# A change to a kernel

A Trainium2 kernel in raw Bass. Each change is traced through the code before it is run; then its result is given, and at the end why.

## The inputs

From the reference program:

~~~python
kernel_name = 'mk_macaron_d1_jaxref_r4_0ed17a'
~~~

The reference program's inputs, by name, type and shape:

~~~text
L0_attn_x: float32 [4, 1024, 512]
L0_attn_W_in: float32 [2048, 512]
L0_attn_conv_w: float32 [1024, 4]
L0_attn_conv_b: float32 [1024]
L0_attn_Wx: float32 [160, 1024]
L0_attn_dt_ln_w: float32 [128]
L0_attn_b_ln_w: float32 [16]
L0_attn_c_ln_w: float32 [16]
L0_attn_Wdt: float32 [1024, 128]
L0_attn_dt_bias: float32 [1024]
L0_attn_A: float32 [1024, 16]
L0_attn_D: float32 [1024]
L0_attn_Wout: float32 [512, 1024]
L0_ffn_gate_w: float32 [1408, 512]
L0_ffn_up_w: float32 [1408, 512]
L0_ffn_down_w: float32 [512, 1408]
L0_ffn_gate_s: float32 [1408]
L0_ffn_up_s: float32 [1408]
L0_ffn_down_s: float32 [512]
~~~

## The kernel

This version passes the check below. Parts that the changes do not touch are left out, as marked.

~~~python
from contextlib import ExitStack
import numpy as np
import concourse.bass as bass
from concourse import mybir
P = 128
TC = 512
NCH = 8
H = 512
NI = 8
N = 16
J = 11
R = 128
HALO = 3
SLOTS = 3
DWELL = 12.0
LAG = 3
CUT = 4
ROUND = ("ffn1", "prep_in", "post", "prep_dt", "ffn2")
NT = 2
RANK = {"z": {}, "l": dict(pe=0, act=0, dve=0, pool=0), "c": dict(act=1, dve=1, pool=1),
        "m": dict(pe=1, act=1, dve=1, pool=1), "d": dict(act=2, dve=2, pool=2),
        "t": dict(pe=0, dve=3, act=3), "s": dict(act=4, dve=4, pool=4)}
GU, DN, WIN, WO = 0, 2 * J, 3 * J, 3 * J + 16
NPIECE = 3 * J + 16 + 8
EPS = 1e-5
F32 = mybir.dt.float32
F32R = mybir.dt.float32r
ALU = mybir.AluOpType
ACT = mybir.ActivationFunctionType
C_GS, C_US, C_DS, C_CW, C_CB, C_DTB, C_D, C_A = 0, 11, 22, 26, 58, 66, 74, 82
C_TLN = 210
NCONST = 211
class Counter:
    def __init__(self, handle):
        self.handle = handle
        self.n = 0
    def up(self, by):
        self.n += by
        return (self, self.n)
def span(eng, n, block):
    if eng == "pe":
        return 0.107 if block else max(n, 64) / 2400.0
    if eng == "act":
        return 0.22 + n / 1200.0
    if eng == "dve":
        return 0.12 + n / 960.0
    return 0.12 + n / 460.0
class Thread:
    def __init__(self, rank, streams, counter, name, engines):
        self.rank = rank
        self.streams = streams
        self.c = {e: counter(f"{name}_{e}") for e in engines}
    def put(self, eng, key, waits, fn, sem, time, table=None):
        waits = [w for w in waits if w is not None]
        self.streams.setdefault((eng, key), (self.rank, []))[1].append((waits, fn, sem, time, table))
    def op(self, eng, fn, *waits, n=TC, table=None):
        done = self.c[eng].up(1)
        self.put(eng, id(self), waits, fn, (self.c[eng], 1), span(eng, n, False), table)
        return done
    def matmul(self, fn, *waits, n=TC, block=False, last=False):
        done = self.c["pe"].up(1) if last else None
        self.put("pe", id(self), waits, fn, (self.c["pe"], 1) if last else None, span("pe", n, block))
        return done
    def dma(self, counter, out, in_, *waits):
        done = counter.up(16)
        size = 4
        for d in out.shape:
            size *= d
        self.put("sp", id(counter), waits, lambda e: e.dma_start(out, in_), (counter, 16), size / 370e3)
        return done
def merge(streams, start):
# ... lines 72 to 74 left out
    table = [None]
    switched = [0.0]
    dma = [0.0]
# ... lines 78 to 84 left out
    while left:
        best = None
        for eng, those in by_engine.items():
            free = clock.get(eng, 0.0)
            for rank, k in those:
                items = streams[k][1]
                h = heads[k]
                if h == len(items):
                    continue
                waits, _, _, _, tab = items[h]
                at = free
                for c, v in waits:
                    if v <= start.get(c, 0):
                        continue
# ... lines 99 to 102 left out
                else:
# ... lines 104 to 107 left out
                    if best is None or cost < best[0]:
                        best = (cost, at, eng, k)
        assert best is not None, "the streams wait for each other"
        _, at, eng, k = best
        waits, fn, sem, time, tab = streams[k][1][heads[k]]
        heads[k] += 1
        left -= 1
        order.setdefault(eng, []).append((waits, fn, sem, at))
        if eng == "sp":
            clock[eng] = at + 0.06
# ... lines 118 to 134 left out
def play(eng, items, passed):
    for waits, fn, sem, _ in items:
        for counter, value in waits:
            if passed.get(counter, 0) < value:
                passed[counter] = value
                eng.wait_ge(counter.handle, value)
        ins = fn(eng)
        if sem is not None:
            ins.then_inc(sem[0].handle, sem[1])
def macaron(nc, x_in, wp_in, wx_in, wdt_in, const_in, lnw_in, ds_in, ident_in, out):
    ctx = ExitStack()
    with ctx:
        def sb(name, shape, dt=F32):
            return ctx.enter_context(nc.sbuf_tensor(name, shape, dt))
        counters = []
        def counter(name):
            counters.append(Counter(ctx.enter_context(nc.semaphore(name))))
            return counters[-1]
        def dram(name, shape, dt=F32):
            return nc.dram_tensor(name, shape, dt).ap()
        wsp = dram("wsp", [NPIECE, P, 2, 512])
        xn_d = [dram(f"xn{s}_d", [NCH * TC, H]) for s in range(3)]
        x2_d = dram("x2_d", [NCH * TC, H])
        x3_d = dram("x3_d", [NCH * TC, H])
        u_d = dram("u_d", [NCH, NI, P, TC])
        sg_d = dram("sg_d", [NCH, NI, P, TC])
        xd_d = dram("xd_d", [NCH, NI, P, TC])
        dl_d = dram("dl_d", [NCH, NI, P, TC])
        du_d = dram("du_d", [NCH, NI, P, TC])
        b_d = dram("b_d", [NCH, N, TC])
        y_d = dram("y_d", [NCH * TC, NI * P])
        wring = sb("wring", [P, SLOTS, 2, 512], F32R)
        wxs = sb("wxs", [P, 2, NI, R + 2 * N], F32R)
        wdts = sb("wdts", [P, 2, NI * P], F32R)
        xnb = sb("xnb", [P, 4, H])
        xT = sb("xT", [P, 2, 4, TC], F32R)
        act = sb("act", [P, 2, J, TC], F32R)
        th = sb("th", [P, 2, TC])
        aa = sb("aa", [P, 3, TC])
        hd = sb("hd", [P, 3, TC])
        tb = sb("tb", [P, 8, TC])
        hb = sb("hb", [P, 2, TC + 4])
        ssb = sb("ssb", [P, 4, R + 2 * N])
        ssq = sb("ssq", [P, 4, 3])
        rr = sb("rr", [P, 4, 3])
        bn = sb("bn", [P, 4, 32])
        bT = sb("bT", [P, P])
        st = sb("st", [P, 4, 6])
        mv = sb("mv", [P, 4, 2])
        ve = sb("ve", [P, 4])
        rs = sb("rs", [P, 4])
        mhalf = sb("mhalf", [P, 12])
        hsave = sb("hsave", [P, NI, 4])
        cst = sb("cst", [P, NCONST])
        csh = sb("csh", [P, 11 + 11 + 4 + 40])
        lnw = sb("lnw", [P, 2 * N])
        ident = sb("ident", [P, P])
        losum = sb("losum", [P, WIN])
        lored = sb("lored", [P, 4])
        flag = sb("flag", [1, 1])
        sp3 = sb("sp3", [P, 5, TC])
        dls = sb("dls", [P, 4, TC])
        dus = sb("dus", [P, 4, TC])
        bring = sb("bring", [P, 2, TC])
        sbuf = sb("sbuf", [P, 3, 4, TC])
        acc = sb("acc", [P, 4, 512])
        dsb = sb("dsb", [P, H])
        carry = sb("carry", [P, N, NI])
        cT = sb("cT", [P, 4, 4, N])
        pm = [ctx.enter_context(nc.psum_tensor(f"pm{i}", [P, 512], F32)) for i in range(6 - NT)]
        pa = [ctx.enter_context(nc.psum_tensor(f"pa{i}", [P, 512], F32)) for i in range(2)]
        pt = [ctx.enter_context(nc.psum_tensor(f"pt{i}", [P, 512], F32)) for i in range(NT)]
        streams = {}
        ENG = ("act", "dve", "pool", "pe")
        Z = Thread(RANK["z"], streams, counter, "z", ENG)
        M = Thread(RANK["m"], streams, counter, "m", ENG)
        L = Thread(RANK["l"], streams, counter, "l", ENG)
        D = Thread(RANK["d"], streams, counter, "d", ENG)
        S = Thread(RANK["s"], streams, counter, "s", ENG)
        T = Thread(RANK["t"], streams, counter, "t", ENG)
        C = Thread(RANK["c"], streams, counter, "c", ENG)
        threads = (Z, M, L, D, S, T, C)
        def ld(name, n=1):
            return [counter(f"{name}{i}") for i in range(n)]
        l_const, l_w, l_wst = ld("l_const"), ld("l_w", SLOTS), ld("l_wst", 4)
        l_xn, l_x, st_x, st_xn = ld("l_xn")[0], ld("l_x")[0], ld("st_x")[0], ld("st_xn")[0]
        st_u, st_g, st_dl, l_u = ld("st_u", 2), ld("st_g", 2), ld("st_dl", 2), ld("l_u", 2)
        st_b, l_y, l_g = ld("st_b")[0], ld("l_y", 4), ld("l_g", 3)
        l_dl, l_du, l_b, st_y = ld("l_dl", 4), ld("l_du", 4), ld("l_b", 2), ld("st_y", 2)
        st_xd, l_xd, l_ud, st_du = ld("st_xd", 3), ld("l_xd", 2), ld("l_ud", 2), ld("st_du", 2)
        stores = []
        def col(i, n=1):
            return cst[:, i:i + n]
        H_GS, H_US, H_DS, H_CW, H_CB = 0, 11, 22, 26, 58
        hc = lambda i: csh[:, i:i + 1]
        c0 = l_const[0]
        for dst, src in ((cst[:, :], const_in), (ident[:, :], ident_in),
# ... lines 232 to 236 left out
        Z.op("dve", lambda e: e.tensor_tensor(csh[:, 11:22], csh[:, 0:11], col(C_US, 11), ALU.mult), t_h1)
        t_dsb = Z.op("dve", lambda e: e.tensor_scalar(dsb[:, :], dsb[:, :], 0.5, None, ALU.mult))
        t_csh = Z.op("dve", lambda e: e.tensor_scalar(csh[:, 22:66], col(C_DS, 44), 0.5, None, ALU.mult))
        def stats(tt, t_x):
            t = L.op("dve", lambda e: e.bn_stats(st[:, tt, :], tb[:, 4 + tt, :]), t_x)
            return L.op("dve", lambda e: e.bn_aggr(mv[:, tt, :], st[:, tt, :]), t, n=16)
        def normalise(free, ln_out, s, c, t_mv):
            t = L.op("dve", lambda e: e.tensor_scalar(ve[:, :], mv[:, :, 1], EPS, None, ALU.add), t_mv, n=16)
            t = L.op("pool", lambda e: e.tensor_tensor(rs[:, :], ve[:, :], mhalf[:, 0:4], ALU.pow), t, t_half, n=900)
            for tt in range(4):
                t_xn = L.op("dve", lambda e, tt=tt: e.tensor_scalar(
                    tb[:, tt, :], tb[:, 4 + tt, :], mv[:, tt, 0:1], rs[:, tt:tt + 1],
                    ALU.subtract, ALU.mult), t, *free.get("tb0", ()), n=TC // 2)
            dst = xn_d[s][c * TC:(c + 1) * TC, :].rearrange("(t p) h -> p t h", p=P)
            ln_out[s, c] = L.dma(st_xn, dst, tb[:, 0:4, :], t_xn)
            free["tb0"] = (ln_out[s, c],)
            free["tb4"] = free.get("tb4", ()) + (t_xn,)
            return t_xn
        def pre_norm(free, ln_out, c):
            t = M.dma(l_x, tb[:, 4:8, :], x_in[c * TC:(c + 1) * TC, :].rearrange("(t p) h -> p t h", p=P),
                      *free.get("tb4", ()))
            for tt in range(4):
                t_mv = stats(tt, t)
            free["tb4"] = ()
            normalise(free, ln_out, 0, c, t_mv)
# ... lines 262 to 285 left out
            def load_raw(n):
                raw_tok[n] = Z.dma(l_raw[n % 4], sbuf[:, 0, n % 4, :], wp_in[n], raw_free[n % 4])
# ... lines 288 to 321 left out
        def build(light):
# ... lines 323 to 341 left out
            def piece(n):
                k = ring_pos[1]
                assert plan[k][0] == n, (k, plan[k], n)
                while ring_pos[0] < min(k + SLOTS, len(plan)):
                    if ring_pos[0] >= SLOTS and ring_pos[0] - SLOTS >= k:
                        break
                    ring_load()
                ring_pos[1] += 1
                return k % SLOTS, ring_tok[k]
            def release(slot, tok):
                t_slot_free[slot] = tok
            bank_n = [0]
            bank_free = [()] * (6 - NT)
            def bank():
                b = bank_n[0] % (6 - NT)
                bank_n[0] += 1
                return b, bank_free[b]
            PARTS = ((0, 0), (0, 1), (1, 0))
            HALF = ((0, 0), (0, 1))
            def mm(b, lhs, rhs, nk, n, waits, pairs=PARTS):
                total = len(pairs) * nk
                i = 0
                for pw, px in pairs:
                    for k in range(nk):
                        i += 1
                        f = lambda e, pw=pw, px=px, k=k, first=(i == 1), end=(i == total): e.matmul(
                            pm[b][:, 0:n], lhs(pw, k), rhs(px, k), start=first, stop=end)
                        t = M.matmul(f, *(waits if i == 1 else ()), n=n, last=(i == total))
                return t
            def turn(b, blocks, waits):
                for i, (dst, src) in enumerate(blocks):
                    f = lambda e, dst=dst, src=src: e.matmul(dst, src, ident[:, :], is_transpose=True,
                                                             start=True, stop=True)
                    w = tuple(waits) if i == 0 else ()
                    t = M.matmul(f, *w, block=True, last=(i == len(blocks) - 1))
                return t
            free = {}
            def freed(name):
                return free.get(name, ())
            def split(b_or_src, hi, lo, t_src, hi_eng="act", lo_eng="dve", waits=()):
                t_hi = M.op(hi_eng, lambda e: e.activation(hi, b_or_src, ACT.Copy), t_src, *waits)
                t_lo = M.op(lo_eng, lambda e: e.tensor_tensor(lo, b_or_src, hi, ALU.subtract), t_hi)
                return t_hi, t_lo
            def load_xn(s, c, ready):
                src = xn_d[s][c * TC:(c + 1) * TC, :].rearrange("(t p) h -> p t h", p=P)
                return M.dma(l_xn, xnb[:, :, :], src, *freed("xnb"), *ready)
            def make_xT(t_in, src=xnb):
                toks = []
                for k in range(4):
                    b, w = bank()
                    t = turn(b, [(pm[b][:, t * P:(t + 1) * P], src[:, t, k * P:(k + 1) * P])
                                 for t in range(4)], (t_in, *w))
                    t_hi, t_lo = split(pm[b][:, :], xT[:, 0, k, :], xT[:, 1, k, :], t, waits=freed("xT"))
                    bank_free[b] = (t_hi, t_lo)
                    toks += [t_hi, t_lo]
# ... lines 397 to 404 left out
            free.update(first_free)
            def tail(nk, first_piece, scale, t_act, x_src, x_dst, s, c, last_out=False):
                t_x = M.dma(l_x, tb[:, 4:8, :], x_src[c * TC:(c + 1) * TC, :].rearrange("(t p) h -> p t h", p=P),
                            *freed("tb4"), *x_ready.get((id(x_src), c), ()))
# ... lines 409 to 455 left out
            def ffn(first, c):
                s_in, s_out = (0, 1) if first else (2, None)
                t_xT = make_xT(xn_tok.pop((s_in, c)))
                prefetch()
                a_tok = []
                for j in range(J):
                    r, q = j % 3, j % 2
                    slot, t_w = piece(GU + 2 * j)
                    b, w = bank()
                    t = gemm(b, slot, t_w, w, t_xT, 0 if light else None)
                    t_th = M.op("act", lambda e, b=b, q=q, j=j: e.activation(
                        th[:, q, :], pm[b][:, :], ACT.Tanh, scale=hc(H_GS + j)), t, *freed(("th", q)), table="tanh")
                    t_a = M.op("dve", lambda e, b=b, r=r, q=q: e.scalar_tensor_tensor(
                        aa[:, r, :], th[:, q, :], 1.0, pm[b][:, :], ALU.add, ALU.mult), t_th, *freed(("aa", r)))
                    free["th", q] = (t_a,)
                    bank_free[b] = (t_a,)
                    if not light:
                        slot, t_w = piece(GU + 2 * j + 1)
                    b, w = bank()
                    t = gemm(b, slot, t_w, w, t_xT, 1 if light else None)
                    t_h = M.op("dve", lambda e, b=b, r=r, j=j: e.scalar_tensor_tensor(
                        hd[:, r, :], aa[:, r, :], hc(H_US + j), pm[b][:, :], ALU.mult, ALU.mult),
                        t, t_a, *freed(("hd", r)))
                    bank_free[b] = (t_h,)
                    free["aa", r] = (t_h,)
                    t_hi, t_lo = split(hd[:, r, :], act[:, 0, j, :], act[:, 1, j, :], t_h, lo_eng="pool", waits=freed("act"))
                    free["hd", r] = (t_hi, t_lo)
                    a_tok.append((t_hi, t_lo))
                free["xT"] = (t,)
                if first:
                    tail(J, DN, None, a_tok, x_in, x2_d, 1, c)
                else:
                    tail(J, DN, None, a_tok, x3_d, out, None, c, last_out=True)
            def gemm(b, slot, t_w, w, t_xT, half=None):
                t = mm(b, lambda p, k: wring[:, slot, p if half is None else half, k * P:(k + 1) * P],
                       lambda p, k: xT[:, p, k, :], 4, TC, (t_w, *w, *t_xT), PARTS if half is None else HALF)
                if half != 0:
                    release(slot, t)
                return t
# ... lines 495 to 497 left out
            def prep_in(c):
# ... lines 499 to 503 left out
                prefetch(0 if c == 0 else 1)
                u_tok, g_tok = [], []
                for i in range(NI):
                    r = i % 2
                    slot, t_w = piece(WIN + i)
                    b, w = bank()
                    t = gemm(b, slot, t_w, w, t_xT)
                    t_h = M.op("act", lambda e, b=b, r=r: e.activation(
                        hb[:, r, HALO:HALO + TC], pm[b][:, :], ACT.Copy), t, *freed(("hb", r)))
                    bank_free[b] = (t_h,)
                    if even:
                        t_halo = C.op("dve", lambda e, r=r: e.memset(hb[:, r, 0:HALO], 0.0), *freed(("hb", r)), n=1)
                        hs_tok[i] = C.op("dve", lambda e, r=r, i=i: e.tensor_copy(
                            hsave[:, i, 0:HALO], hb[:, r, TC:TC + HALO]), t_h, n=1)
                    else:
                        t_halo = C.op("dve", lambda e, r=r, i=i: e.tensor_copy(
                            hb[:, r, 0:HALO], hsave[:, i, 0:HALO]), t_h, hs_tok[i], *freed(("hb", r)), n=1)
                    cw = lambda k, i=i: hc(H_CW + 4 * i + k)
                    t_c = C.op("dve", lambda e, r=r, i=i, cw=cw: e.tensor_scalar(
                        aa[:, r, :], hb[:, r, 0:TC], cw(0), hc(H_CB + i), ALU.mult, ALU.add),
                        t_h, t_halo, *freed(("aa", r)), n=350)
                    for k in range(1, 4):
                        t_c = C.op("dve", lambda e, r=r, k=k, cw=cw: e.scalar_tensor_tensor(
                            aa[:, r, :], hb[:, r, k:k + TC], cw(k), aa[:, r, :], ALU.mult, ALU.add), t_c)
                    free["hb", r] = (t_c, hs_tok[i])
                    t_th = C.op("act", lambda e, r=r: e.activation(th[:, 0, :], aa[:, r, :], ACT.Tanh),
                                t_c, *freed(("th", 0)), table="tanh")
                    t_u = C.op("dve", lambda e, r=r: e.scalar_tensor_tensor(
                        hd[:, r, :], th[:, 0, :], 1.0, aa[:, r, :], ALU.add, ALU.mult), t_th, *freed(("hd", r)))
                    free["th", 0] = free["aa", r] = (t_u,)
                    t_hi = C.op("act", lambda e, r=r, i=i: e.activation(act[:, 0, i, :], hd[:, r, :], ACT.Copy),
                                t_u, *freed("act"))
                    t_lo = C.op("pool", lambda e, r=r, i=i: e.tensor_tensor(
                        act[:, 1, i, :], hd[:, r, :], act[:, 0, i, :], ALU.subtract), t_hi)
                    t_st = C.dma(st_u[r], u_d[c, i], hd[:, r, :], t_u)
                    u_tok.append(t_st)
                    free["hd", r] = (t_hi, t_lo, t_st)
                    slot, t_w = piece(WIN + NI + i)
                    b, w = bank()
                    t = gemm(b, slot, t_w, w, t_xT)
# ... lines 544 to 574 left out
                for tt in range(4):
                    L.op("dve", lambda e, tt=tt: e.tensor_scalar(
                        ssb[:, tt, 0:R], ssb[:, tt, 0:R], rr[:, tt, 0:1], None, ALU.mult), t_rr, n=R)
                    L.op("dve", lambda e, tt=tt: e.scalar_tensor_tensor(
                        bn[:, tt, 0:N], ssb[:, tt, R:R + N], rr[:, tt, 1:2], lnw[:, 0:N], ALU.mult, ALU.mult),
                        *freed("bn"), n=N)
                    t_ct = L.op("dve", lambda e, tt=tt: e.scalar_tensor_tensor(
                        cT[:, c % 4, tt, :], ssb[:, tt, R + N:R + 2 * N], rr[:, tt, 2:3], lnw[:, N:2 * N],
                        ALU.mult, ALU.mult), *cT_free.get(c % 4, ()), n=N)
                free["rr"] = (t_ct,)
                halves[c] = (t_ct, u_tok)
                post_ready[c] = (u_tok, g_tok)
            def prep_dt(c):
                t_ct, u_tok = halves.pop(c)
                b, w = bank()
                t = turn(b, [(pm[b][:, tt * P:(tt + 1) * P], ssb[:, tt, 0:R]) for tt in range(4)],
                         (t_ct, *w))
                free["ssb"] = (t,)
                t_hi, t_lo = split(pm[b][:, :], act[:, 0, NI, :], act[:, 1, NI, :], t, waits=freed("act"))
                bank_free[b] = (t_hi, t_lo)
                b, w = bank()
                t = turn(b, [(pm[b][:, 0:P], bn[:, :, :].rearrange("p a b -> p (a b)"))], w)
                free["bn"] = (t,)
                t_bt = M.op("act", lambda e, b=b: e.activation(bT[:, :], pm[b][:, 0:P], ACT.Copy),
                            t, *freed("bT"), n=P)
                bank_free[b] = (t_bt,)
                for tt in range(4):
                    t_bs = M.dma(st_b, b_d[c, :, tt * P:(tt + 1) * P], bT[32 * tt:32 * tt + N, :], t_bt)
                free["bT"] = (t_bs,)
                x_tok = []
                for i in range(NI):
                    r = i % 3
                    b, w = bank()
                    t = mm(b, lambda p, k, i=i: wdts[:, p, i * P:(i + 1) * P], lambda p, k: act[:, p, NI, :],
                           1, TC, (*w, t_hi, t_lo))
                    t_x = M.op("act", lambda e, b=b, r=r, i=i: e.activation(
                        hd[:, r, :], pm[b][:, :], ACT.Identity, bias=col(C_DTB + i)), t, *freed(("hd", r)))
                    bank_free[b] = (t_x,)
                    t_st = M.dma(st_xd[r], xd_d[c, i], hd[:, r, :], t_x)
                    x_tok.append(t_st)
                    free["hd", r] = (t_st,)
                free["act"] = free["act"] + (t,)
                d_tok = []
                for i in range(NI):
                    v = i % 2
                    X_, E_, W_ = sp3[:, v, :], sp3[:, 4, :], sp3[:, 2 + v, :]
                    t_x = D.dma(l_xd[v], X_, xd_d[c, i], x_tok[i], *freed(("spX", v)))
                    t_e = D.op("act", lambda e, X_=X_, E_=E_, W_=W_: e.activation(E_, X_, ACT.Abs), t_x, *freed("spE"))
                    t_e = D.op("act", lambda e, X_=X_, E_=E_, W_=W_: e.activation(E_, E_, ACT.Exp, scale=-1.0), t_e)
                    t_w = D.op("act", lambda e, X_=X_, E_=E_, W_=W_: e.activation(W_, E_, ACT.Identity, bias=1.0), t_e, *freed(("spW", v)))
                    t_q = D.op("dve", lambda e, X_=X_, E_=E_, W_=W_: e.scalar_tensor_tensor(
                        W_, W_, 1.0, E_, ALU.subtract, ALU.subtract), t_w)
                    t_l = D.op("act", lambda e, X_=X_, E_=E_, W_=W_: e.activation(E_, E_, ACT.Ln, bias=1.0), t_q, table="ln")
                    t_l = D.op("dve", lambda e, X_=X_, E_=E_, W_=W_: e.tensor_tensor(E_, E_, W_, ALU.subtract), t_l)
                    t_u = D.dma(l_ud[v], W_, u_d[c, i], u_tok[i], t_l)
                    t_d = D.op("dve", lambda e, X_=X_, E_=E_, W_=W_: e.scalar_tensor_tensor(
                        X_, X_, 0.0, E_, ALU.max, ALU.add), t_l)
                    free["spE"] = (t_d,)
                    t_du = D.op("pool", lambda e, X_=X_, E_=E_, W_=W_: e.tensor_tensor(W_, X_, W_, ALU.mult), t_d, t_u)
                    t_s1 = D.dma(st_dl[v], dl_d[c, i], X_, t_d)
                    t_s2 = D.dma(st_du[v], du_d[c, i], W_, t_du)
                    free["spX", v] = (t_s1, t_du)
                    free["spW", v] = (t_s2,)
                    d_tok.append((t_s1, t_s2))
                scan_ready[c] = (d_tok, t_bs, t_ct)
            def post(c):
                u_tok, g_tok = post_ready[c]
                y_tok = y_ready[c]
                a_tok = []
                for i in range(NI):
                    r, q, v = i % 3, i % 2, i % 4
                    w0 = freed("tb0") if i < 4 else ()
                    ysl = tb[:, v, :].rearrange("p (t n) -> p t n", t=4)
                    t_y = M.dma(l_y[v], ysl, y_d[c * TC:(c + 1) * TC, i * P:(i + 1) * P].rearrange(
                        "(t p) n -> p t n", p=P), y_tok[i // 4], *w0, *freed(("yb", v)))
                    t_u = M.dma(l_u[q], th[:, q, :], u_d[c, i], u_tok[i], *freed(("th", q)))
                    t_g = M.dma(l_g[r], aa[:, r, :], sg_d[c, i], g_tok[i], *freed(("aa", r)))
                    b, w = bank()
                    t = turn(b, [(pm[b][:, tt * P:(tt + 1) * P], ysl[:, tt, :]) for tt in range(4)], (t_y, *w))
                    free["yb", v] = (t,)
                    t_m = M.op("dve", lambda e, b=b, q=q, r=r, i=i: e.scalar_tensor_tensor(
                        hd[:, r, :], th[:, q, :], col(C_D + i), pm[b][:, :], ALU.mult, ALU.add),
                        t, t_u, *freed(("hd", r)))
                    bank_free[b] = (t_m,)
                    free["th", q] = (t_m,)
                    t_h = M.op("dve", lambda e, r=r: e.tensor_tensor(
                        hd[:, r, :], hd[:, r, :], aa[:, r, :], ALU.mult), t_m, t_g)
                    free["aa", r] = (t_h,)
                    t_hi, t_lo = split(hd[:, r, :], act[:, 0, i, :], act[:, 1, i, :], t_h, lo_eng="pool", waits=freed("act"))
                    free["hd", r] = (t_hi, t_lo)
                    a_tok.append((t_hi, t_lo))
                free["tb0"] = freed("tb0") + (t,)
                for v in range(4):
                    free["yb", v] = ()
                tail(NI, WO, 0.5, a_tok, x2_d, x3_d, 2, c)
            y_ready = {}
            sfree = {}
            bload = {}
            def sf(name):
                return sfree.get(name, ())
            cT_free = {}
            turn_no = [0]
            pt_no = [0]
            def scan(c):
                d_tok, t_b, t_ct = scan_ready[c]
                second = c % 2 == 1
                g0 = turn_no[0]
                dl_tok, du_tok, b_tok = {}, {}, {}
                def load_d(ig, k):
                    dl_tok[ig, k] = S.dma(l_dl[k], dls[:, k, :], dl_d[c, 4 * ig + k], d_tok[4 * ig + k][0],
                                          *sf(("dl", k)))
                def load_u(ig, k):
                    du_tok[ig, k] = S.dma(l_du[k], dus[:, k, :], du_d[c, 4 * ig + k], d_tok[4 * ig + k][1],
                                          *sf("du"))
                def load_b(g):
                    s2 = (g0 + g) % 2
                    b_tok[g] = S.dma(l_b[s2], bring[:, s2, :], b_d[c, g % N:g % N + 1, :].broadcast_to([P, TC]),
                                     t_b, *sf(("b", s2)))
# ... lines 693 to 696 left out
                for g in range(2 * N):
# ... lines 698 to 710 left out
                    if n == N - 1:
                        sfree["du"] = (t_p,)
                        if ig == 0:
                            for k in range(4):
                                load_u(1, k)
                    for k in range(4):
                        i = 4 * ig + k
                        pb = k % 2
                        t_e = S.op("act", lambda e, k=k, i=i, pb=pb, n=n: e.activation(
                            pa[pb][:, :], dls[:, k, :], ACT.Exp, scale=col(C_A + i * N + n)),
                            dl_tok[ig, k], *sf(("pa", pb)))
                        if n == N - 1:
                            sfree["dl", k] = (t_e,)
                            if ig == 0:
                                load_d(1, k)
                        init = carry[:, n, i:i + 1] if second else 0.0
                        d = sbuf[:, s3, k, :]
                        t_sc = S.op("dve", lambda e, d=d, pb=pb, init=init: e.tensor_tensor_scan(
                            d, pa[pb][:, :], d, init, ALU.mult, ALU.add), t_e, t_ps[k],
                            *(sf("carry") if second else ()))
                        sfree["pa", pb] = (t_sc,)
                    t_c = None
                    if second:
                        sfree["carry_rd"] = (t_sc,)
                    else:
                        t_c = S.op("act", lambda e, s3=s3, ig=ig, n=n: e.activation(
                            carry[:, n, 4 * ig:4 * ig + 4], sbuf[:, s3, :, TC - 1], ACT.Copy),
                            t_sc, *sf("carry_rd"), n=4)
                        sfree["carry"] = (t_c,)
                    for tt in range(4):
# ... lines 741 to 761 left out
                    if n == N - 1:
                        t_s = T.dma(st_y[ig], y_d[c * TC:(c + 1) * TC, ig * 512:(ig + 1) * 512].rearrange(
                            "(t p) n -> p t n", p=P), acc[:, :, :], t_a)
                        sfree["acc"] = (t_s,)
                        y_ready.setdefault(c, []).append(t_s)
                cT_free[c % 4] = (t_a,)
                turn_no[0] += 2 * N
            hs_tok = [None] * NI
            t_small = [None]
            xn_tok = {}
            order = []
            for c in range(NCH + LAG):
                m = [(k, c - (LAG if k in ("post", "ffn2") else 0)) for k in ROUND]
                order += [(kind, k) for kind, k in m if 0 <= k < NCH]
            for kind, c in order:
                if kind[:3] == "ffn":
                    if light:
                        plan.extend((GU + 2 * j, "pair") for j in range(J))
                        plan.extend((DN + k, "pair") for k in range(0, J - 1, 2))
                        plan.append((DN + J - 1, "one"))
                    else:
                        plan.extend((n, "both") for n in range(GU, WIN))
# ... lines 784 to 789 left out
            KIND = dict(ffn1=0, prep_in=1, ffn2=2)
            want = [(KIND[k], c) for k, c in order if k in KIND and (k, c) != ("prep_in", 0)]
            def prefetch(step=1):
                at[0] += step
                if at[0] < len(want) and want[at[0]] in ln_out:
                    xn_tok[want[at[0]]] = load_xn(*want[at[0]], (ln_out[want[at[0]]],))
            def need_xn(key):
                if key not in xn_tok:
                    xn_tok[key] = load_xn(*key, (ln_out[key],))
# ... lines 799 to 806 left out
            for i in range(3):
                sfree["sb", i] = tuple(t for p in part_free for t in p)
            stage = dict(ffn1=lambda c: ffn(True, c), ffn2=lambda c: ffn(False, c), prep_in=prep_in,
                         prep_dt=prep_dt, post=post)
            for kind, c in order:
                if kind == "post":
                    scan(c)
                if kind in KIND and (kind, c) != ("prep_in", 0):
                    need_xn((KIND[kind], c))
                stage[kind](c)
# ... lines 817 to 819 left out
        orders = {}
# ... lines 821 to 833 left out
        block = ctx.enter_context(nc.Block())
# ... lines 835 to 850 left out
        def _(e):
            run(e, "sp")
        @block.scalar
        def _(e):
            run(e, "act")
        @block.vector
        def _(e):
            run(e, "dve")
        @block.gpsimd
        def _(e):
            run(e, "pool")
        @block.tensor
        def _(e):
            run(e, "pe")
def _cols(v, n):
    return np.ascontiguousarray(np.asarray(v).reshape(n, P).T)
def _pieces(w, rows, kk):
    return np.asarray(w).reshape(rows, P, kk, P).transpose(0, 3, 2, 1).reshape(rows, P, kk * P)
def kernel(**inputs):
# ... lines 870 to 891 left out
    args = [nc.dram_tensor(k, v.shape, mybir.dt.from_np(v.dtype), kind="ExternalInput").ap()
            for k, v in arrays.items()]
    out = nc.dram_tensor("out", [NCH * TC, H], F32, kind="ExternalOutput").ap()
# ... lines 895 to 898 left out
~~~

## The check

Each version is built for the chip and then run in the instruction-level simulator with its race detector on. The run must end, and the outputs must be finite and agree with the reference within bounds. A version can fail by a data race, a semaphore race, a deadlock, NaN or inf, wrong values, a read of memory that it has not written, or a refusal by the build. The simulator fills memory that was never written with NaN and refuses most reads of bytes that still belong to an earlier tile.

## Change 1, to the kernel above

~~~diff
--- before.py
+++ after.py
@@ -14,8 +14,8 @@
 SLOTS = 3
 DWELL = 12.0
 LAG = 3
-CUT = 4
-ROUND = ("ffn1", "prep_in", "post", "prep_dt", "ffn2")
+CUT = 2
+ROUND = (("ffn1", 0), ("dt3", 1), ("prep_in", 0), ("dt0", 0), ("post", LAG), ("dt1", 0), ("ffn2", LAG), ("dt2", 0))
 NT = 2
 RANK = {"z": {}, "l": dict(pe=0, act=0, dve=0, pool=0), "c": dict(act=1, dve=1, pool=1),
         "m": dict(pe=1, act=1, dve=1, pool=1), "d": dict(act=2, dve=2, pool=2),
@@ -39,12 +39,12 @@
         return (self, self.n)
 def span(eng, n, block):
     if eng == "pe":
-        return 0.107 if block else max(n, 64) / 2400.0
+        return max(n / 2400.0, 0.107)
     if eng == "act":
         return 0.22 + n / 1200.0
     if eng == "dve":
-        return 0.12 + n / 960.0
-    return 0.12 + n / 460.0
+        return 0.14 + n / 960.0
+    return 0.13 + n / 455.0
 class Thread:
     def __init__(self, rank, streams, counter, name, engines):
         self.rank = rank
@@ -158,7 +158,6 @@
         x3_d = dram("x3_d", [NCH * TC, H])
         u_d = dram("u_d", [NCH, NI, P, TC])
         sg_d = dram("sg_d", [NCH, NI, P, TC])
-        xd_d = dram("xd_d", [NCH, NI, P, TC])
         dl_d = dram("dl_d", [NCH, NI, P, TC])
         du_d = dram("du_d", [NCH, NI, P, TC])
         b_d = dram("b_d", [NCH, N, TC])
@@ -173,7 +172,7 @@
         aa = sb("aa", [P, 3, TC])
         hd = sb("hd", [P, 3, TC])
         tb = sb("tb", [P, 8, TC])
-        hb = sb("hb", [P, 2, TC + 4])
+        tsT = sb("tsT", [P, 2, TC], F32R)
         ssb = sb("ssb", [P, 4, R + 2 * N])
         ssq = sb("ssq", [P, 4, 3])
         rr = sb("rr", [P, 4, 3])
@@ -183,6 +182,7 @@
         mv = sb("mv", [P, 4, 2])
         ve = sb("ve", [P, 4])
         rs = sb("rs", [P, 4])
+        nb = sb("nb", [P, 4])
         mhalf = sb("mhalf", [P, 12])
         hsave = sb("hsave", [P, NI, 4])
         cst = sb("cst", [P, NCONST])
@@ -192,7 +192,9 @@
         losum = sb("losum", [P, WIN])
         lored = sb("lored", [P, 4])
         flag = sb("flag", [1, 1])
-        sp3 = sb("sp3", [P, 5, TC])
+        spx = sb("spx", [P, 2, TC])
+        spe = sb("spe", [P, 2, TC])
+        spw = sb("spw", [P, 2, TC])
         dls = sb("dls", [P, 4, TC])
         dus = sb("dus", [P, 4, TC])
         bring = sb("bring", [P, 2, TC])
@@ -218,10 +220,10 @@
             return [counter(f"{name}{i}") for i in range(n)]
         l_const, l_w, l_wst = ld("l_const"), ld("l_w", SLOTS), ld("l_wst", 4)
         l_xn, l_x, st_x, st_xn = ld("l_xn")[0], ld("l_x")[0], ld("st_x")[0], ld("st_xn")[0]
-        st_u, st_g, st_dl, l_u = ld("st_u", 2), ld("st_g", 2), ld("st_dl", 2), ld("l_u", 2)
+        st_u, st_g, st_dl, l_u = ld("st_u", 2), ld("st_g", 2), ld("st_dl")[0], ld("l_u", 2)
         st_b, l_y, l_g = ld("st_b")[0], ld("l_y", 4), ld("l_g", 3)
         l_dl, l_du, l_b, st_y = ld("l_dl", 4), ld("l_du", 4), ld("l_b", 2), ld("st_y", 2)
-        st_xd, l_xd, l_ud, st_du = ld("st_xd", 3), ld("l_xd", 2), ld("l_ud", 2), ld("st_du", 2)
+        l_ud, st_du = ld("l_ud")[0], ld("st_du")[0]
         stores = []
         def col(i, n=1):
             return cst[:, i:i + n]
@@ -243,10 +245,12 @@
         def normalise(free, ln_out, s, c, t_mv):
             t = L.op("dve", lambda e: e.tensor_scalar(ve[:, :], mv[:, :, 1], EPS, None, ALU.add), t_mv, n=16)
             t = L.op("pool", lambda e: e.tensor_tensor(rs[:, :], ve[:, :], mhalf[:, 0:4], ALU.pow), t, t_half, n=900)
+            t = L.op("dve", lambda e: e.scalar_tensor_tensor(
+                nb[:, :], mv[:, :, 0], -1.0, rs[:, :], ALU.mult, ALU.mult), t, n=4)
             for tt in range(4):
-                t_xn = L.op("dve", lambda e, tt=tt: e.tensor_scalar(
-                    tb[:, tt, :], tb[:, 4 + tt, :], mv[:, tt, 0:1], rs[:, tt:tt + 1],
-                    ALU.subtract, ALU.mult), t, *free.get("tb0", ()), n=TC // 2)
+                t_xn = L.op("act", lambda e, tt=tt: e.activation(
+                    tb[:, tt, :], tb[:, 4 + tt, :], ACT.Identity, bias=nb[:, tt:tt + 1],
+                    scale=rs[:, tt:tt + 1]), t, *free.get("tb0", ()))
             dst = xn_d[s][c * TC:(c + 1) * TC, :].rearrange("(t p) h -> p t h", p=P)
             ln_out[s, c] = L.dma(st_xn, dst, tb[:, 0:4, :], t_xn)
             free["tb0"] = (ln_out[s, c],)
@@ -508,29 +512,27 @@
                     slot, t_w = piece(WIN + i)
                     b, w = bank()
                     t = gemm(b, slot, t_w, w, t_xT)
-                    t_h = M.op("act", lambda e, b=b, r=r: e.activation(
-                        hb[:, r, HALO:HALO + TC], pm[b][:, :], ACT.Copy), t, *freed(("hb", r)))
-                    bank_free[b] = (t_h,)
+                    cw = lambda k, i=i: hc(H_CW + 4 * i + k)
+                    t_c = C.op("act", lambda e, b=b, r=r, i=i, cw=cw: e.activation(
+                        aa[:, r, :], pm[b][:, :], ACT.Identity, bias=hc(H_CB + i), scale=cw(3)),
+                        t, *freed(("aa", r)))
                     if even:
-                        t_halo = C.op("dve", lambda e, r=r: e.memset(hb[:, r, 0:HALO], 0.0), *freed(("hb", r)), n=1)
-                        hs_tok[i] = C.op("dve", lambda e, r=r, i=i: e.tensor_copy(
-                            hsave[:, i, 0:HALO], hb[:, r, TC:TC + HALO]), t_h, n=1)
-                    else:
-                        t_halo = C.op("dve", lambda e, r=r, i=i: e.tensor_copy(
-                            hb[:, r, 0:HALO], hsave[:, i, 0:HALO]), t_h, hs_tok[i], *freed(("hb", r)), n=1)
-                    cw = lambda k, i=i: hc(H_CW + 4 * i + k)
-                    t_c = C.op("dve", lambda e, r=r, i=i, cw=cw: e.tensor_scalar(
-                        aa[:, r, :], hb[:, r, 0:TC], cw(0), hc(H_CB + i), ALU.mult, ALU.add),
-                        t_h, t_halo, *freed(("aa", r)), n=350)
+                        hs_tok[i] = C.op("dve", lambda e, b=b, i=i: e.tensor_copy(
+                            hsave[:, i, 0:HALO], pm[b][:, TC - HALO:TC]), t, n=1)
                     for k in range(1, 4):
-                        t_c = C.op("dve", lambda e, r=r, k=k, cw=cw: e.scalar_tensor_tensor(
-                            aa[:, r, :], hb[:, r, k:k + TC], cw(k), aa[:, r, :], ALU.mult, ALU.add), t_c)
-                    free["hb", r] = (t_c, hs_tok[i])
-                    t_th = C.op("act", lambda e, r=r: e.activation(th[:, 0, :], aa[:, r, :], ACT.Tanh),
-                                t_c, *freed(("th", 0)), table="tanh")
-                    t_u = C.op("dve", lambda e, r=r: e.scalar_tensor_tensor(
-                        hd[:, r, :], th[:, 0, :], 1.0, aa[:, r, :], ALU.add, ALU.mult), t_th, *freed(("hd", r)))
-                    free["th", 0] = free["aa", r] = (t_u,)
+                        t_c = C.op("dve", lambda e, b=b, r=r, k=k, cw=cw: e.scalar_tensor_tensor(
+                            aa[:, r, k:TC], pm[b][:, 0:TC - k], cw(3 - k), aa[:, r, k:TC], ALU.mult, ALU.add),
+                            t_c)
+                        if not even:
+                            t_c = C.op("dve", lambda e, i=i, r=r, k=k, cw=cw: e.scalar_tensor_tensor(
+                                aa[:, r, 0:k], hsave[:, i, HALO - k:HALO], cw(3 - k), aa[:, r, 0:k],
+                                ALU.mult, ALU.add), t_c, hs_tok[i], n=1)
+                    t_th = C.op("act", lambda e, b=b, r=r: e.activation(pm[b][:, :], aa[:, r, :], ACT.Tanh),
+                                t_c, table="tanh")
+                    t_u = C.op("dve", lambda e, b=b, r=r: e.scalar_tensor_tensor(
+                        hd[:, r, :], pm[b][:, :], 1.0, aa[:, r, :], ALU.add, ALU.mult), t_th, *freed(("hd", r)))
+                    free["aa", r] = (t_u,)
+                    bank_free[b] = (t_u,)
                     t_hi = C.op("act", lambda e, r=r, i=i: e.activation(act[:, 0, i, :], hd[:, r, :], ACT.Copy),
                                 t_u, *freed("act"))
                     t_lo = C.op("pool", lambda e, r=r, i=i: e.tensor_tensor(
@@ -583,15 +585,17 @@
                         ALU.mult, ALU.mult), *cT_free.get(c % 4, ()), n=N)
                 free["rr"] = (t_ct,)
                 halves[c] = (t_ct, u_tok)
+                scan_ready[c] = [None] * NI, [None], t_ct
                 post_ready[c] = (u_tok, g_tok)
-            def prep_dt(c):
-                t_ct, u_tok = halves.pop(c)
+            tsT_tok = {}
+            def dt0(c):
+                t_ct, u_tok = halves[c]
                 b, w = bank()
                 t = turn(b, [(pm[b][:, tt * P:(tt + 1) * P], ssb[:, tt, 0:R]) for tt in range(4)],
                          (t_ct, *w))
                 free["ssb"] = (t,)
-                t_hi, t_lo = split(pm[b][:, :], act[:, 0, NI, :], act[:, 1, NI, :], t, waits=freed("act"))
-                bank_free[b] = (t_hi, t_lo)
+                tsT_tok[c] = split(pm[b][:, :], tsT[:, 0, :], tsT[:, 1, :], t, waits=freed("tsT"))
+                bank_free[b] = tsT_tok[c]
                 b, w = bank()
                 t = turn(b, [(pm[b][:, 0:P], bn[:, :, :].rearrange("p a b -> p (a b)"))], w)
                 free["bn"] = (t,)
@@ -601,42 +605,46 @@
                 for tt in range(4):
                     t_bs = M.dma(st_b, b_d[c, :, tt * P:(tt + 1) * P], bT[32 * tt:32 * tt + N, :], t_bt)
                 free["bT"] = (t_bs,)
-                x_tok = []
-                for i in range(NI):
-                    r = i % 3
+                scan_ready[c][1][0] = t_bs
+                softplus(c, 0)
+            def softplus(c, part):
+                u_tok = halves[c][1]
+                i0 = 2 * part
+                for k in range(2):
+                    i = i0 + k
                     b, w = bank()
-                    t = mm(b, lambda p, k, i=i: wdts[:, p, i * P:(i + 1) * P], lambda p, k: act[:, p, NI, :],
-                           1, TC, (*w, t_hi, t_lo))
-                    t_x = M.op("act", lambda e, b=b, r=r, i=i: e.activation(
-                        hd[:, r, :], pm[b][:, :], ACT.Identity, bias=col(C_DTB + i)), t, *freed(("hd", r)))
+                    t = mm(b, lambda p, kk, i=i: wdts[:, p, i * P:(i + 1) * P], lambda p, kk: tsT[:, p, :],
+                           1, TC, (*w, *tsT_tok[c]))
+                    t_x = M.op("act", lambda e, b=b, k=k, i=i: e.activation(
+                        spx[:, k, :], pm[b][:, :], ACT.Identity, bias=col(C_DTB + i)), t, *freed("spX"))
                     bank_free[b] = (t_x,)
-                    t_st = M.dma(st_xd[r], xd_d[c, i], hd[:, r, :], t_x)
-                    x_tok.append(t_st)
-                    free["hd", r] = (t_st,)
-                free["act"] = free["act"] + (t,)
-                d_tok = []
-                for i in range(NI):
-                    v = i % 2
-                    X_, E_, W_ = sp3[:, v, :], sp3[:, 4, :], sp3[:, 2 + v, :]
-                    t_x = D.dma(l_xd[v], X_, xd_d[c, i], x_tok[i], *freed(("spX", v)))
-                    t_e = D.op("act", lambda e, X_=X_, E_=E_, W_=W_: e.activation(E_, X_, ACT.Abs), t_x, *freed("spE"))
-                    t_e = D.op("act", lambda e, X_=X_, E_=E_, W_=W_: e.activation(E_, E_, ACT.Exp, scale=-1.0), t_e)
-                    t_w = D.op("act", lambda e, X_=X_, E_=E_, W_=W_: e.activation(W_, E_, ACT.Identity, bias=1.0), t_e, *freed(("spW", v)))
-                    t_q = D.op("dve", lambda e, X_=X_, E_=E_, W_=W_: e.scalar_tensor_tensor(
-                        W_, W_, 1.0, E_, ALU.subtract, ALU.subtract), t_w)
-                    t_l = D.op("act", lambda e, X_=X_, E_=E_, W_=W_: e.activation(E_, E_, ACT.Ln, bias=1.0), t_q, table="ln")
-                    t_l = D.op("dve", lambda e, X_=X_, E_=E_, W_=W_: e.tensor_tensor(E_, E_, W_, ALU.subtract), t_l)
-                    t_u = D.dma(l_ud[v], W_, u_d[c, i], u_tok[i], t_l)
-                    t_d = D.op("dve", lambda e, X_=X_, E_=E_, W_=W_: e.scalar_tensor_tensor(
-                        X_, X_, 0.0, E_, ALU.max, ALU.add), t_l)
-                    free["spE"] = (t_d,)
-                    t_du = D.op("pool", lambda e, X_=X_, E_=E_, W_=W_: e.tensor_tensor(W_, X_, W_, ALU.mult), t_d, t_u)
-                    t_s1 = D.dma(st_dl[v], dl_d[c, i], X_, t_d)
-                    t_s2 = D.dma(st_du[v], du_d[c, i], W_, t_du)
-                    free["spX", v] = (t_s1, t_du)
-                    free["spW", v] = (t_s2,)
-                    d_tok.append((t_s1, t_s2))
-                scan_ready[c] = (d_tok, t_bs, t_ct)
+                if part == 3:
+                    free["tsT"] = (t,)
+                n = 2 * TC
+                t_e = D.op("act", lambda e: e.activation(spe[:, :, :], spx[:, :, :], ACT.Abs), t_x, *freed("spE"), n=n)
+                t_e = D.op("act", lambda e: e.activation(spe[:, :, :], spe[:, :, :], ACT.Exp, scale=-1.0), t_e,
+                           n=n, table="tanh")
+                t_w = D.op("act", lambda e: e.activation(spw[:, :, :], spe[:, :, :], ACT.Identity, bias=1.0), t_e,
+                           *freed("spW"), n=n)
+                t_q = D.op("dve", lambda e: e.scalar_tensor_tensor(
+                    spw[:, :, :], spw[:, :, :], 1.0, spe[:, :, :], ALU.subtract, ALU.subtract), t_w, n=n)
+                t_l = D.op("act", lambda e: e.activation(spe[:, :, :], spe[:, :, :], ACT.Ln, bias=1.0), t_q,
+                           n=n, table="ln")
+                t_l = D.op("dve", lambda e: e.tensor_tensor(spe[:, :, :], spe[:, :, :], spw[:, :, :], ALU.subtract),
+                           t_l, n=n)
+                t_u = D.dma(l_ud, spw[:, :, :], u_d[c, i0:i0 + 2].rearrange("k p n -> p k n"),
+                            u_tok[i0], u_tok[i0 + 1], t_l)
+                t_d = D.op("dve", lambda e: e.scalar_tensor_tensor(
+                    spx[:, :, :], spx[:, :, :], 0.0, spe[:, :, :], ALU.max, ALU.add), t_l, n=n)
+                free["spE"] = (t_d,)
+                t_du = D.op("pool", lambda e: e.tensor_tensor(spw[:, :, :], spx[:, :, :], spw[:, :, :], ALU.mult),
+                            t_d, t_u, n=n)
+                t_s1 = D.dma(st_dl, dl_d[c, i0:i0 + 2].rearrange("k p n -> p k n"), spx[:, :, :], t_d)
+                t_s2 = D.dma(st_du, du_d[c, i0:i0 + 2].rearrange("k p n -> p k n"), spw[:, :, :], t_du)
+                free["spX"] = (t_s1, t_du)
+                free["spW"] = (t_s2,)
+                for k in range(2):
+                    scan_ready[c][0][i0 + k] = (t_s1, t_s2)
             def post(c):
                 u_tok, g_tok = post_ready[c]
                 y_tok = y_ready[c]
@@ -653,12 +661,12 @@
                     t = turn(b, [(pm[b][:, tt * P:(tt + 1) * P], ysl[:, tt, :]) for tt in range(4)], (t_y, *w))
                     free["yb", v] = (t,)
                     t_m = M.op("dve", lambda e, b=b, q=q, r=r, i=i: e.scalar_tensor_tensor(
-                        hd[:, r, :], th[:, q, :], col(C_D + i), pm[b][:, :], ALU.mult, ALU.add),
-                        t, t_u, *freed(("hd", r)))
-                    bank_free[b] = (t_m,)
+                        pm[b][:, :], th[:, q, :], col(C_D + i), pm[b][:, :], ALU.mult, ALU.add),
+                        t, t_u)
                     free["th", q] = (t_m,)
-                    t_h = M.op("dve", lambda e, r=r: e.tensor_tensor(
-                        hd[:, r, :], hd[:, r, :], aa[:, r, :], ALU.mult), t_m, t_g)
+                    t_h = M.op("dve", lambda e, b=b, r=r: e.tensor_tensor(
+                        hd[:, r, :], pm[b][:, :], aa[:, r, :], ALU.mult), t_m, t_g, *freed(("hd", r)))
+                    bank_free[b] = (t_h,)
                     free["aa", r] = (t_h,)
                     t_hi, t_lo = split(hd[:, r, :], act[:, 0, i, :], act[:, 1, i, :], t_h, lo_eng="pool", waits=freed("act"))
                     free["hd", r] = (t_hi, t_lo)
@@ -676,7 +684,7 @@
             turn_no = [0]
             pt_no = [0]
             def scan(c):
-                d_tok, t_b, t_ct = scan_ready[c]
+                d_tok, (t_b,), t_ct = scan_ready[c]
                 second = c % 2 == 1
                 g0 = turn_no[0]
                 dl_tok, du_tok, b_tok = {}, {}, {}
@@ -718,7 +726,7 @@
                         pb = k % 2
                         t_e = S.op("act", lambda e, k=k, i=i, pb=pb, n=n: e.activation(
                             pa[pb][:, :], dls[:, k, :], ACT.Exp, scale=col(C_A + i * N + n)),
-                            dl_tok[ig, k], *sf(("pa", pb)))
+                            dl_tok[ig, k], *sf(("pa", pb)), table="tanh")
                         if n == N - 1:
                             sfree["dl", k] = (t_e,)
                             if ig == 0:
@@ -727,7 +735,7 @@
                         d = sbuf[:, s3, k, :]
                         t_sc = S.op("dve", lambda e, d=d, pb=pb, init=init: e.tensor_tensor_scan(
                             d, pa[pb][:, :], d, init, ALU.mult, ALU.add), t_e, t_ps[k],
-                            *(sf("carry") if second else ()))
+                            *(sf("carry") if second else ()), n=2 * TC)
                         sfree["pa", pb] = (t_sc,)
                     t_c = None
                     if second:
@@ -771,7 +779,7 @@
             xn_tok = {}
             order = []
             for c in range(NCH + LAG):
-                m = [(k, c - (LAG if k in ("post", "ffn2") else 0)) for k in ROUND]
+                m = [(k, c - lag) for k, lag in ROUND]
                 order += [(kind, k) for kind, k in m if 0 <= k < NCH]
             for kind, c in order:
                 if kind[:3] == "ffn":
@@ -807,7 +815,8 @@
             for i in range(3):
                 sfree["sb", i] = tuple(t for p in part_free for t in p)
             stage = dict(ffn1=lambda c: ffn(True, c), ffn2=lambda c: ffn(False, c), prep_in=prep_in,
-                         prep_dt=prep_dt, post=post)
+                         dt0=dt0, dt1=lambda c: softplus(c, 1), dt2=lambda c: softplus(c, 2),
+                         dt3=lambda c: softplus(c, 3), post=post)
             for kind, c in order:
                 if kind == "post":
                     scan(c)
~~~

### Trace

1. The diff, hunk by hunk.
   - Constants: `CUT` 4→2; `ROUND` becomes (stage, lag) pairs with `dt0`..`dt3`.
   - `span`: cost numbers only.
   - Buffers: `xd_d`, `hb` and `sp3` go; `tsT`, `nb`, `spx`, `spe` and `spw` come.
   - Semaphores: `st_dl`, `l_ud`, `st_du` become single; `st_xd`, `l_xd` go.
   - `normalise`: new DVE op into `nb`; four normalising ops move to ACT.
   - `prep_in`: the convolution reads `pm[b]` directly, `hsave` supplies the halo, and Tanh is written into `pm[b]`.
   - `prep_dt` is split into `dt0` and `softplus(c, part)`, two channels per part.
   - `post`: `t_m` is written in place in PSUM.
   - `scan`, `order`, `stage`: new tuple shape, cost hints, lags and names.

2. Space, in bytes per partition. The printed buffers before the change come to: wring 12288, wxs 10240, wdts 8192, xnb 8192, xT 16384, act 45056, th 4096, aa and hd 12288, tb 16384, hb 4128, ssb 2560, small tiles 3356, sp3 10240, dls and dus 16384, bring 4096, sbuf 24576, acc 8192, dsb 2048, carry 512, cT 1024. The sum is 210236. Removal is 4128+10240=14368; addition is 4096+16+12288=16400. The new sum is 212268 against about 208 KiB. Rounding each tile up to 32 bytes would add about 212, giving 212480. It fits narrowly.

3. Stage order. In round c=0 the order is `ffn1(0)`, `prep_in(0)`, `dt0(0)`, `dt1(0)`, `dt2(0)`. Round 1 has `ffn1(1)`, `dt3(0)`, `prep_in(1)`, `dt0(1)`. Round 3 reaches `post(0)` and so `scan(0)`, long after `dt3(0)`. The last `dt3(7)` is in round 8 and `post(7)` in round 10. Are placeholders read as tokens? `scan_ready[c]` starts with `[None] * NI`, but channels 0..7 and `scan_ready[c][1][0]` are all filled before `scan(c)` is emitted. `halves[c]` is no longer popped, so parts 1 to 3 find it. No None stands for a real dependency.

4. Deadlock by the new waits? Every token waited on was emitted earlier in Python, and each stream keeps emission order, so emission order is itself a legal schedule. Holding `pm[b]` until `t_u` lengthens bank use, but with four banks the holders never need a later gemm. Lines of `merge` are left out; the printed selection takes only ready heads. Nothing cyclic appears.

5. `normalise`. `nb = -mean*rs`, then `Identity(rs*x + nb)` equals `(x-mean)*rs`. The Trainium skill page on ScalarE allows scale and bias as per-partition operands. `rs` and `nb` are now read on ACT: can the next Pool `pow` overwrite `rs` early? `free["tb4"] = free.get("tb4", ()) + (t_xn,)`, and both `pre_norm` and `tail` load `tb[:, 4:8]` after `freed("tb4")`. The next statistics need that load, then `ve`, then `rs`. The final ACT count also covers the first three ACT ops. The overwrite is ordered. Destination `tb[:, 0:4]` still waits `tb0`.

6. Convolution arithmetic. Start: `aa[t]=cw(3)*x[t]+bias`. For k=1, `aa[1:512] += cw(2)*pm[0:511]`, and odd chunks add `hsave[2:3]` to `aa[0:1]`. For k=3, `aa[3:512] += cw(0)*pm[0:509]`, and `hsave[0:3]` goes to `aa[0:3]`. `hsave` holds x[509..511] from the even chunk, so indices agree; even chunks omit zeros. Each update waits the previous `t_c`. The halo update waits `hs_tok[i]`. Chunk 2 rewrites `hsave[i]` after its gemm, whose bank was released by later `t_u` values covering chunk 1's reads. That closes the reuse.

7. The bank in `prep_in`. On an even chunk ACT reads `pm[b]` for `t_c` after `t`, and DVE runs `tensor_copy(hsave[:, i, 0:HALO], pm[b][:, TC - HALO:TC])`, also after `t`. Are these two ordered? Neither waits the other, so both can read the same bank and quadrants together. No byte is written: both are reads, and ACT writes `aa` while DVE writes `hsave`. As a data race on bytes it closes. As a bank collision it does not: the Trainium skill page on PSUM includes reads against reads. The stated check is the simulator, and the printed lines do not show whether it reports reads against reads. This remains the chief risk.

8. Later writes to that bank. ACT writes Tanh into `pm[b]` after the final DVE `t_c`, whose count includes the earlier `hs_tok` copy in the same thread. DVE reads it after `t_th`. `bank_free[b] = (t_u,)` stops the next matmul until that read finished. Each DVE op has one PSUM input and writes fp32. These are legal and ordered. Dropping `th[:,0]` from this path removes its waits too; remaining users keep their own.

9. `csh` on ACT. `cw(3)` and `hc(H_CB+i)` are now ACT operands, written by the Z op `t_csh`. The wait that brings the prelude to the engines is in omitted lines of `kernel` setup and `run`; no guess is made.

10. `dt0` and `tsT`. Hi and lo are written after `freed("tsT")`, set by part 3's last matmul. `dt3(c-1)` is emitted before `dt0(c)`, so that token covers all earlier parts, matmuls finishing in program order. Every `mm` waits both `tsT_tok[c]` entries. The removed `free["act"]` addition guarded act slot `NI`, no longer read here.

11. `softplus`, parts 0 and 1. Part 0 fills `spx` slots 0 and 1; Abs waits the second M ACT count, covering both. Part 1 waits `spX=(t_s1,t_du)`, so store and multiply are done. `spe` waits `t_d`, its last reader. `spw` waits `t_s2`; its `u_d` reload waits the last DVE read, and the multiply waits `t_u`. Shapes are [128,2,512] on both sides of each DMA. All three loops close.

12. Single DMA semaphores. `st_dl` goes 16, 32, 48...; the second store needs `t_d`, needing refilled `spx`, needing the first store. `st_du` is serial by `spW`, and `l_ud` by `t_u`→`t_du`→`t_s2`→next `spw`. No two increments are in flight together, so no mixed count of 16 arises.

13. `post`. `t_m` rewrites `pm[b]` after `turn`; `t_h` reads it after `t_m`, and releases the bank. The `hd` wait moved to `t_h`, its first writer now. One PSUM input each, so legal.

14. Weighing. Buffer reuse, semaphore counts, indices and operands close in the printed code. The riskiest new writing access is Tanh into `pm[b]`, closed by `t_c` and `bank_free[b] = (t_u,)`. The unresolved item is the two-engine read of an even chunk's bank, which would be B if reported. It has no write, so a pass is the more likely forecast, with B behind it.

Verdict before the run: it passes the check (chance of passing: 62 in 100).

### Result

The version failed with a data race.

~~~text
PsumBankConflict: PSUM bank conflict (core 0): Activation READ(pm2) and the earlier DVE READ(pm2) both use PSUM bank 2, partitions 0-31, and nothing orders them: the earlier instruction is DVE instruction #130 and engine Activation is only synchronized with DVE instructions through #122.
Prior Instruction I-16896 : DVE TensorCopy wait:S[m_pe]>=45 out=[dt.float32@hsave_set:[[32, 128], [1, 3]]] in=[dt.float32@pm2_set+509:[[512, 128], [1, 3]]]  update:S[c_dve]++1
Current Instruction I-7124 : ACT Activation wait:S[m_pe]>=45 out=[dt.float32@aa_set:[[1536, 128], [1, 512]]] in=[dt.float32@pm2_set:[[512, 128], [1, 512]], dt.float32@csh_set+58:[[66, 128], [1, 1]], dt.float32@csh_set+29:[[66, 128], [1, 1]], 0] func=ActivationFunctionType.Identity  update:S[c_act]++1
~~~

## Trying a fix

Step 7 found it: both reads start from `m_pe` >= 45. DVE's `tensor_copy` into `hsave` (I-16896, #130) and ACT's Identity (I-7124, synchronized through #122) share `pm2`, bank 2, unordered. The copy must wait for ACT's `t_c`; every printed later access already follows it.

~~~diff
--- before.py
+++ after.py
@@ -519,5 +519,5 @@
                     if even:
                         hs_tok[i] = C.op("dve", lambda e, b=b, i=i: e.tensor_copy(
-                            hsave[:, i, 0:HALO], pm[b][:, TC - HALO:TC]), t, n=1)
+                            hsave[:, i, 0:HALO], pm[b][:, TC - HALO:TC]), t_c, n=1)
                     for k in range(1, 4):
                         t_c = C.op("dve", lambda e, b=b, r=r, k=k, cw=cw: e.scalar_tensor_tensor(
~~~

At the copy, `t_c` is the ACT token of Identity, which itself waited for the gemm, so the copy follows both. The convolution updates already wait for `t_c`, and Tanh waits for a later `c_dve` count that includes the copy. No cycle, buffer or semaphore is added. The remaining risk is a later fault hidden by this early stop, such as one in the left-out gate lines or the new softplus stages; a pass is likelier. Chance of passing: 80 in 100.

The patched version passed the check.

The run confirms that ordering DVE's copy after ACT's `t_c` cures the fault, and that no second fault was hidden behind it in this check; the patched version was not run on a chip. It is one wait changed, and it gives up only the overlap of the two reads of the bank on even chunks. No other printed line needs the same repair.

## Why change 1 failed

The rule is that two engines must not access one PSUM bank in the same quadrant at the same time, two reads included. The Trainium skill's PSUM page states it, and the check enforces it. Disjoint columns do not help, because the rule goes by bank and quadrant.

Before the change, the copy into `hsave` read `hb` in SBUF and waited for `t_h`, so that only ACT read the bank.

A chip would be exposed too. The skill page reports that ScalarE reads colliding with VectorE reads raise the error and mostly return wrong data. That needs the two reads to overlap in time, which was not run for this kernel.

The trace in hindsight. Step 7 found the exact pair and cited "reads against reads", then left it open: "the printed lines do not show whether it reports reads against reads". Step 14 leaned on "It has no write" and forecast a pass.

The check runs with a race detector on, and the page's rule covers any pair of different engines. The missing order was certain, so it should have led to a forecast of failure.

The code also showed the care needed: in `split`, `t_lo` waits for `t_hi`, which orders DVE's read of the bank after ACT's.

Step 2's sum recounts correctly, 210236 and 212268 bytes.

To carry over. When a change moves a read from an SBUF copy to the PSUM bank itself, check that any two engines that access the same quadrant of that bank, by reads or writes, are ordered by a wait, directly or through a chain of waits. A shared wait on the matmul does not order them, and read against read is a conflict.
